# A change to a kernel

A Trainium2 kernel in raw Bass. Each change is traced through the code before it is run; then its result is given, and at the end why.

## The inputs

From the reference program:

~~~python
kernel_name = 'mk_metaformer_d2_conv_nhwc384_r4_b9c3c1'
~~~

The reference program's inputs, by name, type and shape:

~~~text
x: float32 [16, 32, 32, 96]
L0_conv_Wc: float32 [96, 96]
L0_conv_bc: float32 [96]
L0_conv_Wo: float32 [96, 96]
L0_conv_bo: float32 [96]
L0_conv_W1h: float32 [2, 96]
L0_conv_b1h: float32 [2]
L0_conv_W2h: float32 [1024, 8]
L0_conv_b2h: float32 [1024]
L0_conv_W1w: float32 [2, 96]
L0_conv_b1w: float32 [2]
L0_conv_W2w: float32 [1024, 8]
L0_conv_b2w: float32 [1024]
L0_ffn_gate_w: float32 [96, 4]
L0_ffn_gate_b: float32 [4]
L0_ffn_w1: float32 [4, 96, 384]
L0_ffn_b1: float32 [4, 384]
L0_ffn_w2: float32 [4, 384, 96]
L0_ffn_b2: float32 [4, 96]
L1_conv_W_in: float32 [96, 428]
L1_conv_W_conv: float32 [3, 3, 1, 224]
L1_conv_b_conv: float32 [224]
L1_conv_dt_bias: float32 [12]
L1_conv_A_log: float32 [12]
L1_conv_D_param: float32 [12]
L1_conv_gamma: float32 [192]
L1_conv_beta: float32 [192]
L1_conv_W_out: float32 [192, 96]
L1_ffn_gate_w: float32 [96, 4]
L1_ffn_gate_b: float32 [4]
L1_ffn_w1: float32 [4, 96, 384]
L1_ffn_b1: float32 [4, 384]
L1_ffn_w2: float32 [4, 384, 96]
L1_ffn_b2: float32 [4, 96]
~~~

## The kernel

This version passes the check below. Parts that the changes do not touch are left out, as marked.

~~~python
from contextlib import ExitStack
import concourse.bass as bass
from concourse import mybir
ALU = mybir.AluOpType
ACT = mybir.ActivationFunctionType
AX = mybir.AxisListType
F32 = mybir.dt.float32
F32R = mybir.dt.float32r
P = 128
IMG, SIDE, D = 16, 32, 96
PACK = P // SIDE
G = IMG // PACK
Q = 4
NQ = SIDE // Q
NT = G * NQ
BANK = 512
E0 = 2
SEG = 8
NV = 2 * D + 2 * E0
NEXP, HID = 4, 384
NC = NEXP * HID // P
CPE = HID // P
INNER, NH, HD, NS = 192, 12, 16, 16
CONV = INNER + 2 * NS
XB = CONV + NS
TAPS = 9
CENTRE = TAPS // 2
CONSTS = 4 * P + SIDE + 16
ARENA = 20000
RING = 6
LAG = RING - 1
SPLITS = [0, NC * P, NC * P + NC * D, NC * P + NC * D + 2 * BANK, NC * P + NC * D + (2 + RING) * BANK]
SPLITS.append(SPLITS[-1] + NEXP)
SLOTS = 2
CONVD = CONV + NH
PARTS = [0, 2 * SLOTS * Q * P, 3 * SLOTS * Q * P]
# ... lines 37 to 39 left out
SPLIT = max(SPLITS[-1], PARTS[-1])
POOL_CHUNKS = [1, 3, 5, 7, 9, 11]
HEAD, TAIL = 2 * Q, SIDE // 2
MIXC, FFNC, SSMC = 52, 26, 416
def need(eng, sem, count):
    if not isinstance(count, int) or count > 0:
        eng.wait_ge(sem, count)
def tiles(eng, tile):
    tile(0)
    tile(1)
    with eng.Fori(1, NT // 2 - 1) as pair:
        tile(pair * 2, 0)
        tile(pair * 2 + 1, 1)
    tile(NT - 2)
    tile(NT - 1)
class Chain:
    def __init__(self, eng, sem):
        self.eng, self.sem, self.base, self.n = eng, sem, 0, 0
    def done(self, ins):
        ins.then_inc(self.sem, 1)
        self.n += 1
    def wait(self):
        self.eng.wait_ge(self.sem, self.base + self.n)
    def link(self, ins):
        self.done(ins)
        self.wait()
    def enter(self, i, per):
        self.start = self.base + self.n
        self.base, self.n = i * per + self.start, 0
    def leave(self, rounds, per):
        assert self.n == per, (self.n, per)
        self.base, self.n = self.start + rounds * per, 0
def metaformer(nc, inp, out, stop=9):
    with ExitStack() as ctx:
        def sb(name, shape, dt=F32):
            return ctx.enter_context(nc.sbuf_tensor(name, shape, dt))
        def sem(name):
            return ctx.enter_context(nc.semaphore(name))
        ps = ctx.enter_context(nc.psum_tensor("ps", [P, 8, BANK], F32))
# ... lines 79 to 92 left out
        w1 = sb("w1", [D + 1, NC * P])
        w2 = sb("w2", [P, NC, D])
        b2 = sb("b2", [D, NEXP])
        gw = sb("gw", [D + 1, NEXP])
        xn = sb("xn", [P, SIDE, D])
        rounded = sb("rounded", [P, 2, SPLIT], F32R)
        w1r, w2r, xtr, hidr, gwr = (rounded[:, :, a:b] for a, b in zip(SPLITS[:-1], SPLITS[1:]))
        w2r = w2r.rearrange("p s (c d) -> p s c d", d=D)
        hidr = hidr.rearrange("p s (r n) -> p s r n", r=RING)
        xtr = xtr.rearrange("p s (t n) -> p s t n", t=2)
# ... lines 103 to 111 left out
        def part(*shape):
            n = 1
            for s in shape:
                n *= s
            ap = arena[:, top[0]:top[0] + n]
            top[0] += n
            assert top[0] <= ARENA, top[0]
            names = "abcd"[:len(shape)]
            if len(shape) == 1:
                return ap
            return ap.rearrange(f"p ({' '.join(names)}) -> p {' '.join(names)}", **dict(zip(names[1:], shape[1:])))
# ... lines 123 to 139 left out
        at = part(2, SIDE, SIDE)
# ... lines 141 to 189 left out
        b_apart = part(2, Q, P)
        ct = part(2, Q, SIDE)
        xdt = part(2, Q, NH, HD)
        xw = part(2, Q, NH, HD)
        xd = part(2, Q, NH, HD)
        g4 = part(2, BANK)
        rr = part(Q, NH, SIDE)
        spare = xn[:, 2 * Q:, :].rearrange("p a b -> p (a b)")
        b_rows, c_apart = (spare[:, n * 2 * Q * P:(n + 1) * 2 * Q * P].rearrange("p (k q t) -> p k q t", k=2, q=Q) for n in range(2))
        const_in, mix_in, ffn_in, x_in = sem("const_in"), sem("mix_in"), sem("ffn_in"), sem("x_in")
        ssm_in, x_out = sem("ssm_in"), sem("x_out")
        dve_chain, pool_chain, act_chain = sem("dve_chain"), sem("pool_chain"), sem("act_chain")
        ones_set, prep_pe, prep_done = sem("ones_set"), sem("prep_pe"), sem("prep_done")
        stage_end, waited = sem("stage_end"), sem("waited")
        var_ready, rstd_ready = sem("var_ready"), sem("rstd_ready")
        m_ln, m_b01_pe, m_b01_ev = sem("m_ln"), sem("m_b01_pe"), sem("m_b01_ev")
        m_v_pe, m_v_ev, m_yb, m_yt_pe, m_yt_ev = (sem(n) for n in ("m_v_pe", "m_v_ev", "m_yb", "m_yt_pe", "m_yt_ev"))
        m_z_pe, m_sub, m_exp, m_at, m_w_pe, m_w_add = (sem(n) for n in ("m_z_pe", "m_sub", "m_exp", "m_at", "m_w_pe", "m_w_add"))
        ffn_sems = []
        for l in range(2):
            ffn_sems.append({n: sem(f"f{l}_{n}") for n in (
                "ln", "xt_pe", "xt", "gate_pe", "gate_d", "tanh", "up", "gelu", "low", "low_pool", "down", "y_ev", "yt_pe", "comb")})
        s = {n: sem("s_" + n) for n in (
            "ln", "b0_pe", "b0_ev", "hi", "x3", "cv", "cv_th", "cv_ev", "z_pe", "z_th", "z_ev", "raw", "exp_dt", "a", "cs", "ex",
            "w", "folded", "bt", "apart", "r", "xdt", "xw", "xd", "d_pe", "l", "m", "y_pe", "y", "ds_pe", "s1", "state", "u", "gate", "o_pe", "o_add", "var_y", "rstd_y")}
        block = ctx.enter_context(nc.Block())
        def bank(b, n=1):
            return ps[:, b:b + n, :].rearrange("p a b -> p (a b)")
        def experts_due(t, c, lag):
            first, last = (isinstance(t, int) and t == n for n in (0, NT - 1))
            for before in (0, 1):
                e, n = divmod(c - lag + NC * before, CPE)
                if n == CPE - 1 and 0 <= e < NEXP and not (before and (first or c >= NC)):
                    yield before, e
        def layer_norm(dve, ch, src, dst, n, width, which_eps, count, ready, part=None, own=None):
            if part != 1:
                row_stats(dve, ch, src, n, width, which_eps, own or token_norm)
            if part == 0:
                return
            _, mom, _, has_rstd = own or token_norm
            dve.wait_ge(has_rstd, count)
            mo = mom[:, :, 0:n]
            for r in range(n):
                i = dve.tensor_scalar(dst(r), src(r), mo[:, 0, r:r + 1], mo[:, 5, r:r + 1], ALU.subtract, ALU.mult)
                if ready is not None and (r + 1) % Q == 0:
                    i.then_inc(ready, 1)
        token_norm = (stats, moments, var_ready, rstd_ready)
        y_norm = (stats_y, moments_y, s["var_y"], s["rstd_y"])
        def row_stats(dve, ch, src, n, width, which_eps, own):
            sums, mom, has_var, _ = own
            for r in range(n):
                i = dve.bn_stats(sums[:, r, :], src(r))
                ch.done(i)
            ch.wait()
            sv = sums[:, 0:n, :]
            mo = mom[:, :, 0:n]
            ch.done(dve.tensor_tensor(mo[:, 0, :], sv[:, :, 1], sv[:, :, 4], ALU.add))
            ch.done(dve.tensor_tensor(mo[:, 1, :], sv[:, :, 1], sv[:, :, 4], ALU.subtract))
            ch.link(dve.tensor_tensor(mo[:, 2, :], sv[:, :, 2], sv[:, :, 5], ALU.add))
            ch.done(dve.tensor_scalar(mo[:, 0, :], mo[:, 0, :], 0.5, None, ALU.mult))
# ... lines 250 to 252 left out
        def rstd(pool, n, count, own=None):
            _, mom, has_var, has_rstd = own or token_norm
            pool.wait_ge(has_var, count)
            pool.tensor_tensor(mom[:, 5, 0:n], mom[:, 4, 0:n], half_neg[:, 0:n], ALU.pow).then_inc(has_rstd, 1)
        LN_FFN0 = G
        LN_MIX1 = LN_FFN0 + NT
        LN_FFN1 = LN_MIX1 + NT
        def steps_of_rows(eng, step, enter=None, leave=None, weights=None):
            for r in range(-HEAD, TAIL):
                if r == 0 and weights:
                    weights()
                step(0, r)
            with eng.Fori(0, G - 1) as g:
                if enter:
                    enter(g)
                for r in range(TAIL, TAIL + SIDE):
                    step(g, r)
                if leave:
                    leave()
            for r in range(TAIL + SIDE * (G - 1), SIDE * G + TAIL):
                step(0, r)
        def row(g, r, lag):
            i = r - lag
            return i if not isinstance(g, int) or 0 <= i < G * SIDE else None
        def quad(g, r, lag):
            i = row(g, r, lag)
            return None if i is None or i % Q else i // Q
        T_AHEAD, U_LAG = 3, 11
        BETWEEN = (T_AHEAD + U_LAG) // Q + 1
        def before_t(g, k):
            return g * (3 * NQ) + (k + 2 * (max(0, k - (BETWEEN - 1)) if isinstance(g, int) else k - (BETWEEN - 1)))
        def before_u(g, c):
            return g * (3 * NQ) + (2 * c + (min(c + BETWEEN, NT) if isinstance(g, int) else c + BETWEEN))
        @block.sync
        def _(sp_):
            sp_.dma_start(consts[:, :], inp["consts"]).then_inc(const_in, 16)
            for g in range(G):
                if g:
                    sp_.wait_ge(x_in, 64 * g)
                for b in range(PACK):
                    sp_.dma_start(xr[b * SIDE:(b + 1) * SIDE, g, :, :],
                                  inp["x"][g * PACK + b].rearrange("h w d -> w h d")).then_inc(x_in, 16)
                if g == 0:
                    sp_.dma_start(wc[0:D, 0:D], inp["Wc"]).then_inc(mix_in, 16)
                    sp_.dma_start(wc[0:D, D:D + 1], inp["bc"]).then_inc(mix_in, 16)
                    sp_.dma_start(wo_t[0:D, :], inp["WoT"]).then_inc(mix_in, 16)
                    sp_.dma_start(bo[D:D + 1, :], inp["bo"]).then_inc(mix_in, 16)
                    sp_.dma_start(rhs0[0:D + 1, 2 * D:NV], inp["W1T"]).then_inc(mix_in, 16)
                    sp_.wait_ge(ones_set, 1)
                    for m in range(2):
                        for c in range(SEG):
                            sp_.dma_start(w2z[8 * c:8 * c + 8, m, c * P:(c + 1) * P], inp["W2T"][m, c]).then_inc(mix_in, 16)
                        sp_.dma_start(w2z[64:65, m, :], inp["b2z"][m]).then_inc(mix_in, 16)
            def ffn_weights(l):
                w = inp["ffn"][l]
                sp_.dma_start(w1[0:D, :].rearrange("p (e h) -> p e h", h=HID), w["w1"].rearrange("e d h -> d e h")).then_inc(ffn_in, 16)
                sp_.dma_start(w1[D:D + 1, :], w["b1"]).then_inc(ffn_in, 16)
                sp_.dma_start(w2[:, :, :], w["w2"].rearrange("e (c p) d -> p (e c) d", p=P)).then_inc(ffn_in, 16)
                sp_.dma_start(b2[:, :], w["b2T"]).then_inc(ffn_in, 16)
                sp_.dma_start(gw[0:D, :], w["gate_w"]).then_inc(ffn_in, 16)
                sp_.dma_start(gw[D:D + 1, :], w["gate_b"]).then_inc(ffn_in, 16)
            ffn_weights(0)
            if stop >= 3:
                sp_.wait_ge(stage_end, 1)
                sp_.dma_start(wz0[0:D, :, :], inp["Win_z"]).then_inc(ssm_in, 16)
                sp_.dma_start(wtap0[0:D, CENTRE, CONV:CONV + NH], inp["Win_dt"]).then_inc(ssm_in, 16)
                for n in range(2):
                    sp_.dma_start(wtap0[D + n:D + n + 1, CENTRE, CONV:CONV + NH], inp["dt_bias"]).then_inc(ssm_in, 16)
                sp_.dma_start(winx[0:D, :], inp["Win_x"]).then_inc(ssm_in, 16)
                for n in range(2):
                    sp_.dma_start(wtap0[D + n:D + n + 1, CENTRE, 0:CONV], inp["b_conv"]).then_inc(ssm_in, 16)
                sp_.dma_start(wcv[0:D, :, :], inp["W_conv"].partition_broadcast(D)).then_inc(ssm_in, 16)
                sp_.dma_start(a_log, inp["A_log"].partition_broadcast(P)).then_inc(ssm_in, 16)
                sp_.dma_start(d_par, inp["D_param"].partition_broadcast(P)).then_inc(ssm_in, 16)
                sp_.dma_start(gamma[0:D, :], inp["gamma"]).then_inc(ssm_in, 16)
                sp_.dma_start(beta[0:D, :], inp["beta"]).then_inc(ssm_in, 16)
                sp_.dma_start(wout[0:D, :, :], inp["W_out"]).then_inc(ssm_in, 16)
            if stop >= 4:
                sp_.wait_ge(stage_end, 2)
                ffn_weights(1)
            if stop < 4:
                sp_.wait_ge(stage_end, stop)
            sp_.wait_ge(ffn_in, 96)
            for g in range(G):
                if stop >= 4:
                    sp_.wait_ge(ffn_sems[1]["comb"], (g + 1) * NQ * NEXP)
                for b in range(PACK):
                    sp_.dma_start(out[g * PACK + b].rearrange("h w d -> w h d"),
                                  xr[b * SIDE:(b + 1) * SIDE, g, :, :]).then_inc(x_out, 16)
            if stop >= 4:
                sp_.wait_ge(stage_end, 4)
            sp_.wait_ge(x_out, 16 * IMG)
        @block.gpsimd
        def _(pool):
            ch = Chain(pool, pool_chain)
            def ffn(f, ln_before):
                def tile(t, par=None):
                    par = t % 2 if par is None else par
                    last = isinstance(t, int) and t == NT - 1
                    for n, c in enumerate(POOL_CHUNKS):
                        pool.wait_ge(f["gelu"], t * NC + (c + 1))
                        r = c % RING
                        pool.tensor_tensor(hidr[:, 1, r, :], hid[:, r, :], hidr[:, 0, r, :].bitcast(F32), ALU.subtract).then_inc(f["low_pool"], 1)
                        if n == 0 and not last:
                            rstd(pool, Q, t + (ln_before + 2))
                        if ln_before == LN_FFN0 and isinstance(t, int) and t == NT - 2:
                            fold(n)
                def fold(n):
                    if n == 0:
                        pool.wait_ge(ssm_in, 16 * 13)
                        ch.link(pool.tensor_scalar(winx[0:D, :], winx[0:D, :], 0.5, None, ALU.mult))
                        ch.done(pool.tensor_scalar(wz0[0:D, :, :], wz0[0:D, :, :], 0.5, None, ALU.mult))
                    for t in range(2 * n, min(2 * n + 2, TAPS)):
                        ch.done(pool.tensor_tensor(wtap0[0:D, t, 0:CONV], winx[0:D, :], wcv[0:D, t, :], ALU.mult))
                    if 2 * n < TAPS <= 2 * n + 2:
                        ch.wait()
                        pool.sem_inc(s["folded"], 1)
                rstd(pool, Q, ln_before + 1)
                tiles(pool, tile)
            ch.done(pool.memset(half_neg[:, :], -0.5))
            ch.link(pool.memset(yt[:, :, :], 1.0))
            pool.memset(w2z[:, :, :], 0.0).then_inc(ones_set, 1)
            with pool.Fori(0, G) as g:
                rstd(pool, SIDE, g + 1)
            if stop >= 2:
                ffn(ffn_sems[0], LN_FFN0)
            if stop >= 3:
                pool.wait_ge(stage_end, 2)
                edges = rounded[:, :, 0:PARTS[2]].rearrange("p s (a w) -> p s a w", w=SIDE).bitcast(F32)
                for w in (0, SIDE - 1):
                    ch.link(pool.memset(edges[:, :, :, w:w + 1], 0.0))
                ch.done(pool.memset(b_rows, 0.0))
                ch.link(pool.memset(xbc[:, :, :, CONV:XB], 0.0))
                pool.memset(rest[D:D + 2, :, :].bitcast(F32), 1.0).then_inc(ones_set, 1)
                pool.wait_ge(ones_set, 2)
                def steps_from(g, c, i):
                    if i == 0:
                        pool.wait_ge(s["a"], g * NQ + (c + 1))
                    need(pool, s["d_pe"], g * SIDE + (Q * c + i + 1 - Q))
                    pool.tensor_tensor(
                        rr[:, i, :, :], av[:, c % 2, i, :].unsqueeze(2).to_broadcast([P, NH, SIDE]),
                        tri.unsqueeze(1).to_broadcast([P, NH, SIDE]), ALU.mult).then_inc(s["r"], 1)
                def images_apart(g, c):
                    pool.wait_ge(s["bt"], g * NQ + (c + 1))
                    own = whole.rearrange("p (b n) -> p b n", b=PACK).unsqueeze(1)
                    def spread(dst, src, n):
                        dst = dst.rearrange("p q (b n) -> p q b n", b=PACK)[:, :, :, 0:n]
                        shape = [P, Q, PACK, n]
                        return pool.tensor_tensor(dst, src.unsqueeze(2).to_broadcast(shape), own[:, :, :, 0:n].to_broadcast(shape), ALU.mult)
                    spread(b_apart[:, c % 2], bt[:, :, :], SIDE)
                    spread(c_apart[:, c % 2], ct[:, c % 2], SIDE)
                    spread(b_rows[:, c % 2], xbc[:, c % 2, :, INNER:INNER + NS], NS).then_inc(s["apart"], 1)
                def scaled(c, dst, by, done):
                    xs = xbc[:, c % 2, :, 0:INNER].rearrange("p q (h e) -> p q h e", e=HD)
                    pool.tensor_tensor(dst[:, c % 2], xs, by.unsqueeze(3).to_broadcast([P, Q, NH, HD]), ALU.mult).then_inc(s[done], 1)
                def decayed(g, i):
                    pool.wait_ge(s["state"], g * SIDE + (i + 1))
                    if i % Q == 0:
                        pool.wait_ge(s["ex"], g * NQ + (i // Q + 1))
                    pool.tensor_tensor(st1[:, :, :], st[:, :, :],
                                       ex3[:, i // Q % 2, 2, i % Q, :].unsqueeze(2).to_broadcast([P, NH, HD]), ALU.mult).then_inc(s["s1"], 1)
                def step(g, r):
                    if (i := row(g, r, 6)) is not None:
                        decayed(g, i)
                    if (c := quad(g, r, 4)) is not None:
                        images_apart(g, c)
                        steps_from(g, c, 0)
                        scaled(c, xdt, dt[:, c % 2, :, :], "xdt")
                    if (c := quad(g, r, 5)) is not None:
                        steps_from(g, c, 1)
                        pool.wait_ge(s["w"], g * NQ + (c + 1))
                        scaled(c, xw, wdt[:, :, :], "xw")
                        scaled(c, xd, d_par.unsqueeze(1).to_broadcast([P, Q, NH]), "xd")
                    if (c := quad(g, r, 6)) is not None:
                        steps_from(g, c, 2)
                    if (c := quad(g, r, 7)) is not None:
                        steps_from(g, c, 3)
                    if (c := quad(g, r, 9)) is not None:
                        rstd(pool, Q, g * NQ + (c + 1), y_norm)
                    if (k := quad(g, r, -6)) is not None:
                        rstd(pool, Q, g * NQ + (LN_MIX1 + k + 1))
                steps_of_rows(pool, step)
            if stop >= 4:
                ffn(ffn_sems[1], LN_FFN1)
        @block.scalar
        def _(act):
            act.sem_inc(m_b01_ev, 2)
            with act.Fori(0, G) as g:
                def evacuate(k, dst):
                    act.wait_ge(m_b01_pe, g * (2 * NQ) + (k + 1))
                    act.copy(dst, bank(k % 2)[0:dst.shape[0], 0:dst.shape[1]]).then_inc(m_b01_ev, 1)
                evacuate(0, xt0[0:D, 0:BANK])
                for r in range(SIDE // 2):
                    q = r // 2 + 1
                    if r % 2 == 0 and q < NQ:
                        evacuate(q, xt0[0:D, q % 2 * BANK:(q % 2 + 1) * BANK])
                    act.wait_ge(m_v_pe, g * (SIDE // 2) + (r + 1))
                    act.copy(vc[:, 2 * r:2 * r + 2, :], bank(2 + r % 2).rearrange("p (a b) -> p a b", a=2)[:, :, 0:NV]).then_inc(m_v_ev, 1)
                act.wait_ge(m_yt_pe, g + 1)
                act.copy(yt[0:64, :, :], bank(4)[0:64, 0:2 * P].rearrange("p (a b) -> p a b", a=2)).then_inc(m_yt_ev, 1)
                for m in range(2):
                    act.wait_ge(m_sub, g * 2 + (m + 1))
                    act.activation(at[:, m, :, :], sc[:, :, :], ACT.Exp).then_inc(m_exp, 1)
                for q in range(NQ):
                    evacuate(NQ + q, oh[:, Q * q:Q * q + Q, :].rearrange("p a b -> p (a b)"))
            def ffn(f):
                def tile(t, par=None):
                    def y_out(t, e):
                        act.wait_ge(f["down"], t * NC + CPE * (e + 1))
                        need(act, f["yt_pe"], t * NEXP + (e - 1))
                        act.activation(yte[0:D, e % 2, :], bank(2 + e % 2)[0:D, :], ACT.Identity, bias=b2[:, e:e + 1]).then_inc(f["y_ev"], 1)
                    for c in range(NC):
                        act.wait_ge(f["up"], t * NC + (c + 1))
                        need(act, f["down"], t * NC + (c + 1 - RING))
                        act.activation(hidr[:, 0, c % RING, :], bank(c % 2), ACT.Gelu)
                        act.activation(hid[:, c % RING, :], bank(c % 2), ACT.Gelu).then_inc(f["gelu"], 1)
                        if c == 1:
                            act.wait_ge(f["gate_d"], t + 1)
                            act.activation(gth[:, :, :], gd[:, :, :], ACT.Tanh, scale=0.5).then_inc(f["tanh"], 1)
                        for before, e in experts_due(t, c, LAG + 1):
                            y_out(t - before, e)
                    if isinstance(t, int) and t == NT - 1:
                        for c in range(NC, 2 * NC):
                            for before, e in experts_due(t, c, LAG + 1):
                                y_out(t, e)
                tiles(act, tile)
            if stop >= 2:
                act.wait_ge(stage_end, 1)
                act.wait_ge(ffn_in, 16 * 6)
                ffn(ffn_sems[0])
            if stop >= 3:
                act.wait_ge(ssm_in, 16 * 13)
# ... lines 485 to 487 left out
                def spread(g, k):
                    act.wait_ge(s["b0_pe"], before_t(g, k) + 1)
                    act.copy(x3[0:D, 0, 0, k % SLOTS, :], bank(0)[0:D, :]).then_inc(s["hi"], 1)
                def moved(dst, src, side):
                    dst, src = (a.rearrange("p s (a w) -> p s a w", w=SIDE) for a in (dst, src))
                    to, frm = (slice(1, SIDE), slice(0, SIDE - 1)) if side < 0 else (slice(0, SIDE - 1), slice(1, SIDE))
                    return act.copy(dst[:, :, :, to], src[:, :, :, frm].bitcast(F32))
                third = [slice(n * SIDE, (n + 1) * SIDE) for n in range(4)]
                def shift_most(g, k):
                    act.wait_ge(s["b0_ev"], before_t(g, k) + 2)
                    moved(x3[0:D, :, 1, k % SLOTS, :], x3[0:D, :, 0, k % SLOTS, :], -1)
                    moved(x3[third[3], :, 0, k % SLOTS, :], x3[third[0], :, 0, k % SLOTS, :], 1)
                def shift_rest(g, k):
                    here = x3[:, :, 0, k % SLOTS, :]
                    moved(x3[third[3], :, 1, k % SLOTS, :], here[third[1]], 1)
                    for n, half in enumerate((0, 1, 0)):
                        ins = moved(rest[third[n], k % SLOTS, :].unsqueeze(1), here[third[2], half:half + 1], 1)
                    ins.then_inc(s["x3"], 1)
                def conv_tanh(g, i):
                    act.wait_ge(s["cv"], g * SIDE + (i + 1))
                    need(act, s["cv_ev"], g * SIDE + i)
                    act.activation(th[:, 0:CONV], bank(1 + i % 2)[:, 0:CONV], ACT.Tanh).then_inc(s["cv_th"], 1)
                def decays(g, c):
                    act.wait_ge(s["cs"], g * NQ + (c + 1))
                    act.activation(ex3[:, c % 2, :, :, :].rearrange("p a b c -> p (a b c)"), bank(7)[:, 0:3 * Q * NH], ACT.Exp).then_inc(s["ex"], 1)
                def pair_decay(g, i):
                    act.wait_ge(s["d_pe"], g * SIDE + (i + 1))
                    act.activation(ll[:, i % 2, :, :].rearrange("p a b -> p (a b)"), bank(4)[:, 0:NH * SIDE], ACT.Exp).then_inc(s["l"], 1)
                def z_tanh(g, q, n):
                    act.wait_ge(s["z_pe"], g * (2 * NQ) + (2 * q + n + 1))
                    need(act, s["z_ev"], g * (2 * NQ) + (2 * q + n))
                    act.activation(thz[0:D, :], bank(3)[0:D, :], ACT.Tanh).then_inc(s["z_th"], 1)
                def affine(g, c, n):
                    act.wait_ge(s["b0_pe"], before_u(g, c) + (n + 1))
                    act.activation(g4[0:D, n, :], bank(0)[0:D, :], ACT.Identity, bias=beta[0:D, n:n + 1], scale=gamma[0:D, n:n + 1]).then_inc(s["b0_ev"], 1)
# ... lines 523 to 547 left out
            if stop >= 4:
                act.wait_ge(stage_end, 3)
                act.wait_ge(ffn_in, 16 * 12)
                ffn(ffn_sems[1])
        @block.tensor
        def _(pe):
# ... lines 554 to 556 left out
            def apart():
                pe.sem_inc(waited, 1)
                held[0] += G
            pe.matmul(bank(5)[0:D + 1, 0:D], wc[0:D, 0:D + 1], wo_t[0:D, :], start=True, stop=True).then_inc(prep_pe, 1)
            pe.wait_ge(prep_done, 1)
            with pe.Fori(0, G) as g:
                def bank01(k):
                    pe.wait_ge(m_b01_ev, g * (2 * NQ) + (k + 1))
                def to_columns(q):
                    pe.wait_ge(m_ln, g * NQ + (q + 1))
                    bank01(q)
                    for i in range(Q):
                        ins = pe.transpose(bank(q % 2)[0:D, i * P:(i + 1) * P], xn[:, Q * q + i, :], ident)
                    ins.then_inc(m_b01_pe, 1)
# ... lines 571 to 594 left out
                for m in range(2):
                    pe.wait_ge(m_at, g * 2 + (m + 1))
                    for q in range(NQ):
# ... lines 598 to 602 left out
                        for i in range(Q):
                            w = Q * q + i
                            for b in range(PACK):
                                pb = slice(b * SIDE, (b + 1) * SIDE)
                                val = vh[pb, w, :] if m == 0 else vc[pb, w, 0:D]
                                ins = pe.matmul(bank(2 * m + q % 2)[pb, i * D:(i + 1) * D], at[pb, m, :, w], val, start=True, stop=True)
                        ins.then_inc(m_b01_pe if m == 0 else m_w_pe, 1)
            def product(dst, left, right, start=True, stop=True):
                pe.matmul(dst, left[0], right[0], start=start, stop=False)
                pe.matmul(dst, left[1], right[0], start=False, stop=False)
                return pe.matmul(dst, left[0], right[1], start=False, stop=stop)
            def halves(a):
                return a[:, 0], a[:, 1]
            def ffn(f):
                def x_in_columns(t):
                    pe.wait_ge(f["ln"], t + 1)
                    need(pe, f["xt"], t)
                    for i in range(Q):
                        ins = pe.transpose(bank(4)[0:D, i * P:(i + 1) * P], xn4[:, i, :], ident)
                    ins.then_inc(f["xt_pe"], 1)
                def y_in_rows(t, e):
                    pe.wait_ge(f["y_ev"], t * NEXP + (e + 1))
                    need(pe, f["comb"], t * NEXP + (e - 1))
                    for i in range(Q):
                        ins = pe.transpose(bank(6 + e % 2)[:, i * D:(i + 1) * D], yte[0:D, e % 2, i * P:(i + 1) * P], ident[0:D, 0:D])
                    ins.then_inc(f["yt_pe"], 1)
                def up(t, par, c):
                    need(pe, f["gelu"], t * NC + (c - 1))
                    product(bank(c % 2), halves(w1r[0:D + 1, :, c * P:(c + 1) * P]), halves(xtr[0:D + 1, :, par, :])).then_inc(f["up"], 1)
                def down(t, c):
                    e, n = divmod(c, CPE)
                    if n == 0:
                        need(pe, f["y_ev"], t * NEXP + (e - 1))
                    mine = [x for x in range(NC) if (x in POOL_CHUNKS) == (c in POOL_CHUNKS)]
                    pe.wait_ge(f["low_pool" if c in POOL_CHUNKS else "low"], t * len(mine) + (mine.index(c) + 1))
                    product(bank(2 + e % 2)[0:D, :], halves(w2r[:, :, c, :]), halves(hidr[:, :, c % RING, :]), n == 0, n == CPE - 1).then_inc(f["down"], 1)
                def tile(t, par=None):
                    first, last = (isinstance(t, int) and t == n for n in (0, NT - 1))
                    par = t % 2 if par is None else par
                    if first:
                        x_in_columns(t)
                    pe.wait_ge(f["xt"], t + 1)
                    for c in range(2 * NC if last else NC):
                        if c < NC:
                            up(t, par, c)
                        if c == 0:
                            for i in range(Q):
                                ins = product(bank(5)[:, i * NEXP:(i + 1) * NEXP], halves(xtr[0:D + 1, :, par, i * P:(i + 1) * P]), halves(gwr[0:D + 1, :, :]))
                            ins.then_inc(f["gate_pe"], 1)
                        if LAG <= c < NC + LAG:
                            down(t, c - LAG)
                        elif c < LAG and not first:
                            down(t - 1, NC + c - LAG)
                        if c == 5 and not last:
                            x_in_columns(t + 1)
                        for before, e in experts_due(t, c, LAG + 2):
                            y_in_rows(t - before, e)
                tiles(pe, tile)
            if stop >= 2:
                pe.wait_ge(stage_end, 1)
                ffn(ffn_sems[0])
            if stop >= 3:
                def to_columns(g, k):
                    pe.wait_ge(s["ln"], g * NQ + (k + 1))
                    pe.wait_ge(s["b0_ev"], before_t(g, k) + 1)
                    for i in range(Q):
                        ins = pe.transpose(bank(0)[0:D, i * P:(i + 1) * P], xn[:, k % 2 * Q + i, :], ident)
                    ins.then_inc(s["b0_pe"], 1)
                def conv(g, i):
                    h = i % SIDE
                    if h == 0:
                        pe.wait_ge(s["x3"], g * NQ + (i // Q + 1))
                    if h % Q == Q - 1 and h < SIDE - 1:
                        pe.wait_ge(s["x3"], g * NQ + (i // Q + 2))
                    need(pe, s["cv_ev"], g * SIDE + (i - 1))
                    rows = [y for y in (0, -1, 1) if 0 <= h + y < SIDE]
                    dst = bank(1 + i % 2)
                    for y in rows:
                        slot = (h + y) // Q % SLOTS
                        tokens = slice((h + y) % Q * P, ((h + y) % Q + 1) * P)
                        c = CONV if y else CONVD
                        for n in range(2):
                            w = CONV if n else c
                            for x_part, w_part in ((0, 0), (0, 1), (1, 0)):
                                pe.matmul(dst[:, 0:w], x3[:, x_part, n, slot, tokens], wtap[:, w_part, n, y + 1, 0:w],
                                          start=(y == 0 and n == x_part == w_part == 0), stop=False)
                        k = D if y else D + 2
                        ins = pe.matmul(dst[:, 0:c], rest[0:k, slot, tokens], wrest[0:k, y + 1, 0:c], start=False, stop=(y == rows[-1]))
                    ins.then_inc(s["cv"], 1)
                def z_columns(g, q, n):
                    need(pe, s["z_ev"], g * (2 * NQ) + (2 * q + n))
                    if n == 0:
                        need(pe, s["o_add"], g * NQ + (q - 2))
                    product(bank(3)[0:D, :], halves(wz[0:D, :, n, :]), halves(x3[0:D, :, 0, q % SLOTS, :])).then_inc(s["z_pe"], 1)
                def sums(g, c):
                    pe.wait_ge(s["a"], g * NQ + (c + 1))
                    a = av[:, c % 2, :, :].rearrange("p a b -> p (a b)")
                    for n, w in enumerate((upto, later, whole)):
                        ins = pe.matmul(bank(7)[:, n * Q * NH:(n + 1) * Q * NH], w, a, start=True, stop=True)
                    ins.then_inc(s["cs"], 1)
                def pairs(g, i):
                    c = i // Q
                    need(pe, s["m"], g * SIDE + i)
                    if i % Q == 0:
                        pe.wait_ge(s["apart"], g * NQ + (c + 1))
                    pe.matmul(bank(4)[:, NH * SIDE:NH * SIDE + SIDE], b_apart[:, c % 2, i % Q, :], ct[:, c % 2, i % Q, :], start=True, stop=True)
                    pe.wait_ge(s["r"], g * SIDE + (i + 1))
                    pe.matmul(bank(4)[:, 0:NH * SIDE], later, rr[:, i % Q, :, :].rearrange("p a b -> p (a b)"), start=True, stop=True).then_inc(s["d_pe"], 1)
# ... lines 711 to 726 left out
                def u_columns(g, c, n):
                    pe.wait_ge(s["u"], g * NQ + (c + 1))
                    pe.wait_ge(s["b0_ev"], before_u(g, c) + (n + 1))
                    for i in range(Q):
                        ins = pe.transpose(bank(0)[0:D, i * P:(i + 1) * P], u4[:, i, n * D:(n + 1) * D], ident)
                    ins.then_inc(s["b0_pe"], 1)
                def project(g, c):
                    pe.wait_ge(s["gate"], g * NQ + (c + 1))
                    last = 2 * (c + 3)
                    pe.wait_ge(s["z_ev"], g * (2 * NQ) + (min(last, 2 * NT) if isinstance(g, int) else last))
                    for i in range(Q):
                        for n in range(2):
                            ins = pe.matmul(bank(3)[:, i * D:(i + 1) * D], g4[0:D, n, i * P:(i + 1) * P], wout[0:D, n, :], start=(n == 0), stop=(n == 1))
                    ins.then_inc(s["o_pe"], 1)
# ... lines 741 to 745 left out
                    if (q := quad(g, r, 4)) is not None:
                        z_columns(g, q, 0)
                    if (q := quad(g, r, 5)) is not None:
                        z_columns(g, q, 1)
                    if (k := quad(g, r, -T_AHEAD)) is not None:
                        to_columns(g, k)
                    if (i := row(g, r, 6)) is not None:
                        scan(g, i)
                    if (c := quad(g, r, 5)) is not None:
                        sums(g, c)
                    if (c := quad(g, r, U_LAG)) is not None:
                        u_columns(g, c, 1)
                    if (c := quad(g, r, 14)) is not None:
                        project(g, c)
                    if (i := row(g, r, 5)) is not None:
                        pairs(g, i)
                steps_of_rows(pe, step, weights=lambda: pe.wait_ge(prep_done, 2))
            if stop >= 4:
                pe.wait_ge(stage_end, 3)
                ffn(ffn_sems[1])
            pe.wait_ge(waited, held[0])
        def split(dve, ch, src, dst):
            ch.link(dve.tensor_copy(dst[:, 0], src))
            return dve.tensor_tensor(dst[:, 1], src, dst[:, 0].bitcast(F32), ALU.subtract)
        def mixer1(dve, ch):
            dve.wait_ge(ssm_in, 16 * 13)
            dve.wait_ge(act_chain, 1)
            ch.done(dve.tensor_scalar(neg_a, a_exp, -1.0, None, ALU.mult))
            ch.done(dve.tensor_scalar(wtap0[D:D + 2, CENTRE, 0:CONV], wtap0[D:D + 2, CENTRE, 0:CONV], 0.5, None, ALU.mult))
            def conv_silu(g, i):
                b = bank(1 + i % 2)
                dve.wait_ge(s["cv_th"], g * SIDE + (i + 1))
                ch.done(dve.tensor_copy(dtr[:, i // Q % 2, i % Q, :], b[:, CONV:CONV + NH]))
                dve.scalar_tensor_tensor(xbc[:, i // Q % 2, i % Q, 0:CONV], th[:, 0:CONV], 1.0, b[:, 0:CONV], ALU.add, ALU.mult).then_inc(s["cv_ev"], 1)
            def weigh(g, c):
                dve.wait_ge(s["ex"], g * NQ + (c + 1))
                dve.tensor_tensor(wdt[:, :, :], dt[:, c % 2, :, :], ex3[:, c % 2, 1, :, :], ALU.mult).then_inc(s["w"], 1)
            def attend(g, i):
                dve.wait_ge(s["l"], g * SIDE + (i + 1))
                ch.link(dve.tensor_tensor(gmk, bank(4)[:, NH * SIDE:NH * SIDE + SIDE], tri, ALU.mult))
                dve.tensor_tensor(mm[:, i % 2, :, :], ll[:, i % 2, :, :], gmk.unsqueeze(1).to_broadcast([P, NH, SIDE]), ALU.mult).then_inc(s["m"], 1)
            def gather(g, i):
                c, j = i // Q, i % Q
                y = yy[:, c % 2, j, :].rearrange("p (h e) -> p h e", e=HD)
                heads = bank(5)[:, 0:2 * INNER].rearrange("p (a h e) -> p a h e", a=2, e=HD)
# ... lines 791 to 795 left out
                if i % SIDE == SIDE - 1:
                    dve.memset(st[:, :, :], 0.0).then_inc(s["state"], 1)
                else:
                    dve.tensor_tensor(st[:, :, :], st1[:, :, :], bank(6)[:, 0:INNER].rearrange("p (h e) -> p h e", e=HD), ALU.add).then_inc(s["state"], 1)
                if j == 0:
# ... lines 801 to 804 left out
            def time_steps_begin(g, q):
                x = flat(dtr[:, q % 2, :, :])
                ch.wait()
                dve.scalar_tensor_tensor(sp[:, 0, :], x, -1.0, x, ALU.mult, ALU.max).then_inc(s["raw"], 1)
                ch.done(dve.tensor_scalar(sp[:, 5, :], x, 0.0, None, ALU.max))
                dve.wait_ge(s["cv_ev"], g * SIDE + (Q * q + Q))
                ch.done(dve.transpose(bt[:, :, :], xbc[:, q % 2, :, INNER:INNER + SIDE]))
                dve.transpose(ct[:, q % 2, :, :], xbc[:, q % 2, :, INNER + NS:INNER + NS + SIDE]).then_inc(s["bt"], 1)
            def time_steps(g, q):
# ... lines 814 to 824 left out
                dve.tensor_tensor(av[:, q % 2, :, :], dt[:, q % 2, :, :], neg_a.unsqueeze(1).to_broadcast([P, Q, NH]), ALU.mult).then_inc(s["a"], 1)
            def low(g, k):
                dve.wait_ge(s["hi"], g * NQ + (k + 1))
                dve.tensor_tensor(x3[0:D, 1, 0, k % SLOTS, :], bank(0)[0:D, :], x3[0:D, 0, 0, k % SLOTS, :].bitcast(F32), ALU.subtract).then_inc(s["b0_ev"], 1)
            def z_silu(g, q, n):
                dve.wait_ge(s["z_th"], g * (2 * NQ) + (2 * q + n + 1))
                need(dve, s["gate"], g * NQ + (q - 1))
                dve.scalar_tensor_tensor(szt[0:D, q % 2, n, :], thz[0:D, :], 1.0, bank(3)[0:D, :], ALU.add, ALU.mult).then_inc(s["z_ev"], 1)
            def gate(g, c):
                dve.wait_ge(s["b0_ev"], before_u(g, c) + 3)
                dve.wait_ge(s["z_ev"], g * (2 * NQ) + (2 * c + 2))
                ch.done(dve.tensor_tensor(g4[0:D, 0, :], g4[0:D, 0, :], szt[0:D, c % 2, 0, :], ALU.mult))
                dve.tensor_tensor(g4[0:D, 1, :], g4[0:D, 1, :], szt[0:D, c % 2, 1, :], ALU.mult).then_inc(s["gate"], 1)
            def quad_rows(g, k):
                group = g + k // NQ
                return xr[:, group, k % NQ * Q:(k % NQ + 1) * Q, :]
            def add_output(g, c):
                dve.wait_ge(s["o_pe"], g * NQ + (c + 1))
                rows = quad_rows(g, c)
                dve.tensor_tensor(rows, rows, bank(3)[:, 0:Q * D].rearrange("p (a b) -> p a b", b=D), ALU.add).then_inc(s["o_add"], 1)
            def norm_y(g, c, part):
                if part == 0:
                    ch.wait()
                layer_norm(dve, ch, lambda n: yy[:, c % 2, n, :], lambda n: u4[:, n, :], Q, INNER, 1e-5, g * NQ + (c + 1), s["u"], part, y_norm)
            def norm_x(g, k, part):
                layer_norm(dve, ch, lambda n: quad_rows(g, k)[:, n, :], lambda n: xn[:, k % 2 * Q + n, :], Q, D, 1e-6, g * NQ + (LN_MIX1 + k + 1), s["ln"], part)
# ... lines 851 to 907 left out
        def _(dve):
# ... lines 909 to 918 left out
            def normalise(g):
                dve.wait_ge(x_in, g * 64 + 64)
                layer_norm(dve, ch, lambda r: xr[:, g, r, :], lambda r: xn[:, r, :], SIDE, D, 1e-6, g + 1, m_ln)
            def group(g):
# ... lines 923 to 928 left out
                for m in range(2):
                    z = bank(6 - 2 * m, 2).rearrange("p (i j) -> p i j", j=SIDE)
                    dve.wait_ge(m_z_pe, g * 2 + (m + 1))
                    ch.link(dve.tensor_reduce(row_max, z, AX.X, ALU.max))
                    dve.tensor_tensor(sc[:, :, :], z, row_max.unsqueeze(2).to_broadcast([P, SIDE, SIDE]), ALU.subtract).then_inc(m_sub, 1)
                    dve.wait_ge(m_exp, g * 2 + (m + 1))
                    ch.link(dve.tensor_reduce(row_sum, at[:, m, :, :], AX.X, ALU.add))
# ... lines 936 to 955 left out
            def ffn(f, ln_before):
                def token_rows(t):
                    return xr[:, :, :, :].rearrange("p g h d -> p (g h) d").rearrange("p (t q) d -> p t q d", q=Q)[:, t, :, :]
                def norm(t, part):
                    layer_norm(dve, ch, lambda r: token_rows(t)[:, r, :], lambda r: xn4[:, r, :], Q, D, 1e-5, t + (ln_before + 1), f["ln"], part)
                def combine(t, par, e):
                    dve.wait_ge(f["yt_pe"], t * NEXP + (e + 1))
                    need(dve, f["comb"], t * NEXP + e)
                    for i in range(Q):
                        row = token_rows(t)[:, i, :]
                        ins = dve.scalar_tensor_tensor(row, bank(6 + e % 2)[:, i * D:(i + 1) * D], gm[:, par, i, e:e + 1], row, ALU.mult, ALU.add)
                    ins.then_inc(f["comb"], 1)
                def over(a):
                    return a.unsqueeze(2).to_broadcast([P, Q, NEXP])
                def gate_distance(t):
                    sco = bank(5)[:, 0:Q * NEXP].rearrange("p (a b) -> p a b", b=NEXP)
                    dve.wait_ge(f["gate_pe"], t + 1)
                    ch.link(dve.tensor_reduce(gcol[:, 0, :], sco, AX.X, ALU.max))
                    dve.tensor_tensor(gd[:, :, :], sco, over(gcol[:, 0, :]), ALU.subtract).then_inc(f["gate_d"], 1)
                def gate_rank(t):
                    dve.wait_ge(f["gate_d"], t + 1)
                    other = gd[:, :, :].unsqueeze(2).to_broadcast([P, Q, NEXP, NEXP])
                    own = gd[:, :, :].unsqueeze(3).to_broadcast([P, Q, NEXP, NEXP])
                    ch.done(dve.tensor_tensor(gcmp[:, :, :, :], other, own, ALU.is_gt))
                    ch.link(dve.tensor_tensor(geq[:, :, :, :], other, own, ALU.is_equal))
                    ch.link(dve.tensor_tensor(geq[:, :, :, :], geq[:, :, :, :], lower.unsqueeze(1).to_broadcast([P, Q, NEXP, NEXP]), ALU.mult))
                    ch.link(dve.tensor_tensor(gcmp[:, :, :, :], gcmp[:, :, :, :], geq[:, :, :, :], ALU.add))
                    ch.done(dve.tensor_reduce(gmask[:, :, :], gcmp[:, :, :, :], AX.X, ALU.add))
                def gate_exp(t):
                    dve.wait_ge(f["tanh"], t + 1)
                    ch.link(dve.tensor_scalar(gn[:, :, :], gth[:, :, :], -1.0, 1.0, ALU.mult, ALU.add))
                    ch.link(dve.reciprocal(gn[:, :, :], gn[:, :, :]))
                    ch.link(dve.scalar_tensor_tensor(ge[:, :, :], gth[:, :, :], 1.0, gn[:, :, :], ALU.add, ALU.mult))
                    ch.done(dve.tensor_reduce(gcol[:, 1, :], ge[:, :, :], AX.X, ALU.add))
                    ch.link(dve.scalar_tensor_tensor(gn[:, :, :], gmask[:, :, :], 2.0, ge[:, :, :], ALU.is_lt, ALU.mult))
                def gate_weights(t, par):
                    ch.link(dve.tensor_reduce(gcol[:, 2, :], gn[:, :, :], AX.X, ALU.add))
                    ch.link(dve.scalar_tensor_tensor(gcol[:, 3, :], gcol[:, 1, :], 1e-9, gcol[:, 2, :], ALU.mult, ALU.add))
                    ch.link(dve.reciprocal(gcol[:, 0, :], gcol[:, 3, :]))
                    ch.done(dve.tensor_tensor(gm[:, par, :, :], gn[:, :, :], over(gcol[:, 0, :]), ALU.mult))
                def columns(t, par):
                    dve.wait_ge(f["xt_pe"], t + 1)
                    need(dve, f["up"], t * NC - NC)
                    split(dve, ch, bank(4)[0:D, :], xtr[0:D, :, par, :]).then_inc(f["xt"], 1)
                def tile(t, par=None):
                    first, last = (isinstance(t, int) and t == n for n in (0, NT - 1))
                    par = t % 2 if par is None else par
                    if not isinstance(t, int):
                        ch.enter(t - 2, FFNC)
                    for c in range(2 * NC if last else NC):
                        if c < NC and c not in POOL_CHUNKS:
                            dve.wait_ge(f["gelu"], t * NC + (c + 1))
                            r = c % RING
                            dve.tensor_tensor(hidr[:, 1, r, :], hid[:, r, :], hidr[:, 0, r, :].bitcast(F32), ALU.subtract).then_inc(f["low"], 1)
                        if c == 0:
                            gate_distance(t)
                            if not last:
                                norm(t + 1, 0)
                        if c == 2:
                            gate_rank(t)
                            if not last:
                                norm(t + 1, 1)
                        if c == 6:
                            gate_exp(t)
                            gate_weights(t, par)
                        if c == 7 and not last:
                            columns(t + 1, 1 - par)
                        for before, e in experts_due(t, c, LAG + 3):
                            if e == 0:
                                ch.wait()
                            combine(t - before, 1 - par if before else par, e)
                    if not isinstance(t, int):
                        if par == 0:
                            assert ch.n == FFNC, ch.n
                            ch.base, ch.n = ch.start, 0
                        else:
                            ch.leave(NT - 4, FFNC)
                dve.wait_ge(stage_end, 1 if ln_before == LN_FFN0 else 3)
                dve.wait_ge(ffn_in, 96 if ln_before == LN_FFN0 else 192)
                ch.done(dve.memset(xtr[D:D + 1, 0, :, :].bitcast(F32), 1.0))
                ch.done(dve.memset(xtr[D:D + 1, 1, :, :].bitcast(F32), 0.0))
                ch.done(split(dve, ch, w1[:, :], w1r[0:D + 1]))
                ch.done(split(dve, ch, w2[:, :, :], w2r))
                ch.link(split(dve, ch, gw[:, :], gwr[0:D + 1]))
                norm(0, 0)
                norm(0, 1)
                columns(0, 0)
                tiles(dve, tile)
                dve.wait_ge(f["comb"], NT * NEXP)
            dve.sem_inc(stage_end, 1)
            if stop >= 2:
                ffn(ffn_sems[0], LN_FFN0)
                dve.sem_inc(stage_end, 1)
            if stop >= 3:
                mixer1(dve, ch)
                dve.sem_inc(stage_end, 1)
            if stop >= 4:
                ffn(ffn_sems[1], LN_FFN1)
                dve.sem_inc(stage_end, 1)
_INPUTS = ["consts", "x", "Wc", "bc", "WoT", "bo", "W1T", "W2T", "b2z", "Win_z", "Win_dt", "dt_bias", "Win_x", "b_conv",
           "W_conv", "A_log", "D_param", "gamma", "beta", "W_out"]
_FFN = ["w1", "b1", "w2", "b2T", "gate_w", "gate_b"]
def kernel(**inputs):
    import numpy as np
    import concourse.bacc as bacc
# ... lines 1061 to 1063 left out
    one = k // SIDE == l // SIDE
# ... lines 1065 to 1067 left out
    def mixing(w):
        return w.reshape(SEG, P, SEG).transpose(0, 2, 1)
    w_in = a["L1_conv_W_in"]
    arrays = {
# ... lines 1072 to 1083 left out
    for n in range(2):
        w = {x: a[f"L{n}_ffn_{x}"] for x in ("w1", "b1", "w2", "b2", "gate_w", "gate_b")}
        arrays |= {f"{n}_w1": w["w1"], f"{n}_b1": w["b1"].reshape(1, NEXP * HID), f"{n}_w2": w["w2"], f"{n}_b2T": w["b2"].T,
                   f"{n}_gate_w": w["gate_w"], f"{n}_gate_b": w["gate_b"].reshape(1, NEXP)}
    arrays = {f"in_{x}": np.ascontiguousarray(v) for x, v in arrays.items()}
    nc = bacc.Bacc("TRN2", target_bir_lowering=False, num_devices=1)
    aps = {x: nc.dram_tensor(x, v.shape, mybir.dt.from_np(v.dtype), kind="ExternalInput").ap() for x, v in arrays.items()}
    out = nc.dram_tensor("out", (IMG, SIDE, SIDE, D), F32, kind="ExternalOutput").ap()
# ... lines 1092 to 1094 left out
    r = run_bass_kernel_spmd(nc, [arrays], core_ids=[0])
    return r.results[0]["out"]
~~~

## The check

Each version is built for the chip and then run in the instruction-level simulator with its race detector on. The run must end, and the outputs must be finite and agree with the reference within bounds. A version can fail by a data race, a semaphore race, a deadlock, NaN or inf, wrong values, a read of memory that it has not written, or a refusal by the build. The simulator fills memory that was never written with NaN and refuses most reads of bytes that still belong to an earlier tile. The race detector takes semaphore waits and drains, with what follows from them, as order. Queue order serves between TensorE's matmuls and transposes, except in the row-tile case below; on another engine it does not order a compute instruction's write after an earlier compute instruction's read, whatever the distance. It also counts as data races, when nothing orders them, two engines on one PSUM bank and 32-partition quadrant, reads included; two matmuls from different row tiles of one tiling mode into one bank and quadrant; and two Pool instructions in which different Q7 cores both read or both write the same 16 partitions, the cores being counted from each operand's start partition. A wait on an engine's compute instruction covers its earlier compute instructions. Most reads of SBUF or PSUM bytes last written under another tensor's name are refused, padding included.

## Change 1, to the kernel above

~~~diff
--- before.py
+++ after.py
@@ -208,7 +208,7 @@
         ffn_sems = []
         for l in range(2):
             ffn_sems.append({n: sem(f"f{l}_{n}") for n in (
-                "ln", "xt_pe", "xt", "gate_pe", "gate_d", "tanh", "up", "gelu", "low", "low_pool", "down", "y_ev", "yt_pe", "comb")})
+                "parts", "ln", "xt_pe", "xt", "gate_pe", "gate_d", "tanh", "up", "gelu", "low", "low_pool", "down", "y_ev", "yt_pe", "comb")})
         s = {n: sem("s_" + n) for n in (
             "ln", "b0_pe", "b0_ev", "hi", "x3", "cv", "cv_th", "cv_ev", "z_pe", "z_th", "z_ev", "raw", "exp_dt", "a", "cs", "ex",
             "w", "folded", "bt", "apart", "r", "xdt", "xw", "xd", "d_pe", "l", "m", "y_pe", "y", "ds_pe", "s1", "state", "u", "gate", "o_pe", "o_add", "var_y", "rstd_y")}
@@ -283,6 +283,9 @@
             return g * (3 * NQ) + (k + 2 * (max(0, k - (BETWEEN - 1)) if isinstance(g, int) else k - (BETWEEN - 1)))
         def before_u(g, c):
             return g * (3 * NQ) + (2 * c + (min(c + BETWEEN, NT) if isinstance(g, int) else c + BETWEEN))
+        def split(eng, ch, src, dst):
+            ch.link(eng.tensor_copy(dst[:, 0], src))
+            return eng.tensor_tensor(dst[:, 1], src, dst[:, 0].bitcast(F32), ALU.subtract)
         @block.sync
         def _(sp_):
             sp_.dma_start(consts[:, :], inp["consts"]).then_inc(const_in, 16)
@@ -345,6 +348,11 @@
         @block.gpsimd
         def _(pool):
             ch = Chain(pool, pool_chain)
+            def ffn_parts(l):
+                pool.wait_ge(ffn_in, 96 * (l + 1))
+                ch.link(split(pool, ch, w1[:, :], w1r[0:D + 1]))
+                ch.link(split(pool, ch, gw[:, :], gwr[0:D + 1]))
+                split(pool, ch, w2[:, :, :], w2r).then_inc(ffn_sems[l]["parts"], 1)
             def ffn(f, ln_before):
                 def tile(t, par=None):
                     par = t % 2 if par is None else par
@@ -375,6 +383,7 @@
             with pool.Fori(0, G) as g:
                 rstd(pool, SIDE, g + 1)
             if stop >= 2:
+                ffn_parts(0)
                 ffn(ffn_sems[0], LN_FFN0)
             if stop >= 3:
                 pool.wait_ge(stage_end, 2)
@@ -433,6 +442,9 @@
                         rstd(pool, Q, g * NQ + (LN_MIX1 + k + 1))
                 steps_of_rows(pool, step)
             if stop >= 4:
+                pool.wait_ge(s["cv"], G * SIDE)
+                pool.wait_ge(s["z_pe"], 2 * NT)
+                ffn_parts(1)
                 ffn(ffn_sems[1], LN_FFN1)
         @block.scalar
         def _(act):
@@ -657,6 +669,7 @@
                             x_in_columns(t + 1)
                         for before, e in experts_due(t, c, LAG + 2):
                             y_in_rows(t - before, e)
+                pe.wait_ge(f["parts"], 1)
                 tiles(pe, tile)
             if stop >= 2:
                 pe.wait_ge(stage_end, 1)
@@ -764,9 +777,6 @@
                 pe.wait_ge(stage_end, 3)
                 ffn(ffn_sems[1])
             pe.wait_ge(waited, held[0])
-        def split(dve, ch, src, dst):
-            ch.link(dve.tensor_copy(dst[:, 0], src))
-            return dve.tensor_tensor(dst[:, 1], src, dst[:, 0].bitcast(F32), ALU.subtract)
         def mixer1(dve, ch):
             dve.wait_ge(ssm_in, 16 * 13)
             dve.wait_ge(act_chain, 1)
@@ -1031,12 +1041,8 @@
                         else:
                             ch.leave(NT - 4, FFNC)
                 dve.wait_ge(stage_end, 1 if ln_before == LN_FFN0 else 3)
-                dve.wait_ge(ffn_in, 96 if ln_before == LN_FFN0 else 192)
                 ch.done(dve.memset(xtr[D:D + 1, 0, :, :].bitcast(F32), 1.0))
                 ch.done(dve.memset(xtr[D:D + 1, 1, :, :].bitcast(F32), 0.0))
-                ch.done(split(dve, ch, w1[:, :], w1r[0:D + 1]))
-                ch.done(split(dve, ch, w2[:, :, :], w2r))
-                ch.link(split(dve, ch, gw[:, :], gwr[0:D + 1]))
                 norm(0, 0)
                 norm(0, 1)
                 columns(0, 0)
~~~

### Trace

1. The hunks in order.
- A semaphore `parts` is added per FFN layer.
- `split` moves above the engine blocks and takes any engine.
- New `ffn_parts(l)` on Pool: waits `ffn_in >= 96*(l+1)`, reads `w1`, `gw`, `w2`, writes `w1r`, `gwr`, `w2r` (views of `rounded`, F32R), increments `parts`.
- `ffn_parts(0)` is called before Pool's first `ffn`, with no `stage_end` wait.
- `ffn_parts(1)` is called after waits `s["cv"] >= G*SIDE` and `s["z_pe"] >= 2*NT`.
- PE waits `f["parts"] >= 1` before `tiles`.
- The DVE-only `split` is removed.
- DVE loses its `ffn_in` wait and three splits (six `ch` counts).

2. Numbers. PACK 4, G 4, NQ 8, NT 32, NC 12. SPLITS: 0, 1536, 2688, 3712, 6784, 6788. So `w1r` is columns 0:1536, `w2r` 1536:2688, `xtr` 2688:3712, `hidr` 3712:6784, `gwr` 6784:6788, in both halves. PARTS: 0, 2048, 3072, then left-out entries (lines 37 to 39).

3. Operand legality on Pool. All operands are in SBUF and start at partition 0; `w1` and `gw` cover 97 partitions, `w2` 128. Input and output start partitions match, so each Q7 core keeps to its own 16 partitions. Pool's `hidr[:, 1, r, :]` subtract already builds with an F32R output and a `.bitcast(F32)` input. A Pool `tensor_copy` from F32 into F32R is new; whether the build admits it, or rounds it as VectorE does, the Trainium skill does not say. If it did not round, the high half would hold the full value and the low half 0. `ch.link` between copy and subtract orders that read after its write.

4. Chain counts. Pool's `ch` gains 5 counts per call (copy and subtract for `w1` and `gw`, copy for `w2`). Pool's printed code uses `ch` only outside hardware loops: `fold` runs at the integer `t == NT - 2`. DVE's `enter` takes `self.start = self.base + self.n`, so six fewer counts shift the base consistently and FFNC is unchanged. The DVE memsets of `xtr[D:D+1]` are followed by `ch.wait()` in `row_stats` and by the `xt` increment that PE waits for.

5. Does `ffn_parts(0)` write `rounded` while the first mixer uses it? It runs after `rstd(pool, SIDE, 4)`, and can run while the first mixer is still at work. The printed definitions of `xt0`, `vc`, `oh`, `vh` are left out (lines 79 to 92, 103 to 189), so an alias cannot be shown. The printed uses, `pe.transpose` and plain `pe.matmul` without `halves`, show no use of `rounded`. `ffn_in` receives six increments of 16 before the wait at 96, and the layer 1 loads are issued only after `stage_end >= 2`, so 96 can be met only by all six.

6. Progress in layer 0. Pool finishes the splits without DVE, then runs `rstd(pool, Q, 5)`, which DVE's `norm(0, 1)` needs. PE waits for `stage_end >= 1` and `parts >= 1`, and neither depends on PE's FFN work. No cycle forms.

7. The removed DVE wait on `ffn_in`. DVE's `ffn` reads none of `w1`, `w2`, `gw`, `b2` any more. ACT keeps its own `ffn_in` waits (96, 192) for `b2`.

8. Reload of `w1`, `w2`, `gw`. SP waits `stage_end >= 2`, which DVE raises after `comb >= 128`. That count follows PE's `yt_pe`, whose instructions come after PE's `parts` wait. `parts` sits on Pool's last subtract and covers the earlier ones, so the layer 0 reads precede the DMA writes. Pool's `ffn_in >= 192` can be met only by all twelve loads.

9. Does `ffn_parts(1)` overwrite mixer 1 data still in use? `edges = rounded[:, :, 0:PARTS[2]]` covers columns 0:3072 with 32-wide rows, zeroed at columns 0 and 31, which matches the shifted copies `moved(x3...)` and `moved(rest...)`. The size 2048 = 2*SLOTS*Q*P fits `x3` [P, 2, 2, SLOTS, 512], and the next 1024 fits `rest`; the defining lines themselves are left out. `w1r` and `w2r` (0:2688) overlap that range. Its users in turn:
- PE `conv` reads `x3`, `rest`, `wtap`, `wrest`; `cv` counts one per row, 4*32 = 128 = `G * SIDE`.
- PE `z_columns` reads `x3` and `wz`; `z_pe` counts two per quad, 64 = `2 * NT`.
- ACT `spread`, `shift_most`, `shift_rest` for the last quad k = 31 precede the `s["x3"]` increment 32. In the unrolled tail `conv(0, 123)` has h = 27, `h % Q == 3`, and waits `x3 >= 123//4 + 2 = 32`. Count 128 of `cv` follows that wait, and a wait on ACT's instruction covers its earlier ones.
- DVE `low` writes `x3[0:D, 1, 0]`; `shift_most` waits `b0_ev >= before_t + 2` for it, which chains into the same `x3` count.
- Pool's own memsets of `edges` are linked, and the `rest` memset is followed by `pool.wait_ge(ones_set, 2)`.
Both new waits are at the semaphores' final totals, so only the last increments meet them.

10. `gwr` at 6784:6788 may overlap later PARTS entries, which are left out. The printed candidates for rounded weights, `wtap`, `wrest`, `wz`, are read by PE only in `conv` and `z_columns`, both covered by step 9. `project` uses `g4` (a `part`) and `wout` in plain matmuls, and `scan` is left out.

11. Neighbours on Pool. Before `ffn_parts(1)` stand mixer 1's tail instructions, such as `rstd(..., y_norm)` on `moments_y`, at partition 0 and on other bytes. After it, `rstd(pool, Q, LN_FFN1 + 1)` touches `moments` and `half_neg`, disjoint from `w2r`, with start partition 0, so no core crosses. PE's `cv` and `z_pe` totals are reached in the tail and need nothing from Pool after its step loop, so these waits cannot block for ever.

12. DVE in layer 1 now writes `xtr` and `hidr` right after `stage_end >= 3`, possibly while Pool writes `w1r`, `w2r`, `gwr`. The column ranges are disjoint. PE reads the weights only after `parts >= 1` of layer 1, a separate semaphore with a single increment.

13. Weighing. No printed line gives a certain fault. The riskiest new access is Pool's write of `w1r` and `w2r` over the mixer 1 region before `stage_end` reaches 3; `pool.wait_ge(s["cv"], G * SIDE)` and `pool.wait_ge(s["z_pe"], 2 * NT)` close it for every printed user. Residual risks, in order: an alias of `rounded` in the left-out definitions (a data race, steps 5 and 10), then a build refusal of the F32R copy on Pool (step 3). The forecast is a pass.

Verdict before the run: it passes the check (chance of passing: 72 in 100).

### Result

The version passed the check.

## Why change 1 passed

A near version failed with a data race:

~~~text
RaceCondition: Serialization hazard (Pool instruction with Q7 core 6 writing SBUF partitions 96-111 then Pool instruction with Q7 core 0 writing SBUF partitions 96-111): the earlier instruction is Pool instruction #15 and engine Pool is only synchronized with Pool instructions through #13 when the current instruction issues; two Q7 cores both reading, or both writing, the same 16 SBUF partitions at the same time can corrupt data and hang the Pool engine (seen on trn2 hardware). Make the Pool engine wait for the earlier instruction's completion before it issues the current one.
Earlier instruction:
[cut]
~~~

From that version to this one:

~~~diff
--- before.py
+++ after.py
@@ -351,6 +351,4 @@
             def ffn_parts(l):
                 pool.wait_ge(ffn_in, 96 * (l + 1))
-                ch.link(pool.memset(xtr[D:D + 1, 0, :, :].bitcast(F32), 1.0))
-                ch.link(pool.memset(xtr[D:D + 1, 1, :, :].bitcast(F32), 0.0))
                 ch.link(split(pool, ch, w1[:, :], w1r[0:D + 1]))
                 ch.link(split(pool, ch, gw[:, :], gwr[0:D + 1]))
@@ -1044,4 +1042,6 @@
                             ch.leave(NT - 4, FFNC)
                 dve.wait_ge(stage_end, 1 if ln_before == LN_FFN0 else 3)
+                ch.done(dve.memset(xtr[D:D + 1, 0, :, :].bitcast(F32), 1.0))
+                ch.done(dve.memset(xtr[D:D + 1, 1, :, :].bitcast(F32), 0.0))
                 norm(0, 0)
                 norm(0, 1)
~~~

The change holds because Pool's new writes in `ffn_parts` all start at partition 0: `w1r[0:D + 1]`, `gwr[0:D + 1]` and `w2r`. Each Q7 core therefore writes the same 16 partitions as in the instruction before.

The easiest break was moving the `xtr[D:D + 1, ...]` memsets to Pool as well; this version leaves them on DVE. The rule is the check's and the message's: two unsynchronized Pool instructions must not have different Q7 cores writing the same 16 partitions, cores counted from each operand's start partition.

In the near version the memset starts at partition D = 96, so core 0 writes 96-111. The earlier instruction is likely `rstd(pool, SIDE, 4)`, which starts at partition 0 over all 128, so core 6 writes 96-111; the message is cut. It increments only `rstd_ready`. `pool.wait_ge(ffn_in, ...)` waits on DMAs, and `ch.link` waits only after the memset issues.

The message reports corruption seen on trn2; neither version was run on a chip.

The overlap with mixer 1 data is closed by `s["cv"] >= 128` and `s["z_pe"] >= 64`.

The trace in hindsight. Step 12 is false on one point: DVE writes `hidr` only after its wait on `gelu`, which follows PE's wait on `parts`, so never while Pool writes the weights; what it says of `xtr` and of the disjoint columns stands. Steps 3 and 11 decided the core question: every operand of `ffn_parts` starts at partition 0, the property the near version lost. Step 9 closed the layer 1 overlap; its counts 128, 64 and 32 recompute. Steps 5, 9 and 10 rested on left-out definitions, and step 9 placed `x3` and `rest` in `rounded` by size. In the simulator the pass settles the alias doubt of steps 5 and 10 and the build doubt on Pool's F32R `tensor_copy`; that copy's rounding on a chip is not run.

To carry over. When moving instructions onto Pool, compare each operand's start partition with those of unwaited Pool neighbours; a write starting at partition 96 after one that starts at 0 and reaches partition 96 needs a Pool wait that covers the earlier instruction's completion, or an explicit drain on Pool, before it issues.
